# A change to a kernel

A Trainium2 kernel in raw Bass for eight cores. Each change is traced through the code before it is run; then its result is given, and at the end why.

## The inputs

From the reference program:

~~~python
kernel_name = 'mk_seq_preln_d2_jaxref_r8_fe4e90'
~~~

The reference program's inputs, by name, type and shape, before any split over the cores:

~~~text
L0_attn_hidden_states: float32 [4, 512, 256]
L0_attn_Wq: float32 [256, 2048]
L0_attn_Wk: float32 [256, 2048]
L0_attn_Wv: float32 [256, 2048]
L0_attn_conv_q: float32 [2048, 4]
L0_attn_conv_k: float32 [2048, 4]
L0_attn_conv_v: float32 [2048, 4]
L0_attn_Wf1: float32 [256, 128]
L0_attn_Wf2: float32 [128, 128]
L0_attn_Wb: float32 [256, 16]
L0_attn_A_log: float32 [16]
L0_attn_dt_bias: float32 [128]
L0_attn_Wg: float32 [256, 2048]
L0_attn_bg: float32 [2048]
L0_attn_norm_w: float32 [128]
L0_attn_Wo: float32 [2048, 256]
L0_ffn_router_w: float32 [256, 8]
L0_ffn_gate_w: float32 [8, 256, 256]
L0_ffn_up_w: float32 [8, 256, 256]
L0_ffn_down_w: float32 [8, 256, 256]
L0_ffn_shared_gate_w: float32 [256, 256]
L0_ffn_shared_up_w: float32 [256, 256]
L0_ffn_shared_down_w: float32 [256, 256]
L1_attn_Wq: float32 [256, 256]
L1_attn_bq: float32 [256]
L1_attn_Wk: float32 [256, 256]
L1_attn_bk: float32 [256]
L1_attn_Wv: float32 [256, 256]
L1_attn_bv: float32 [256]
L1_attn_Wo: float32 [256, 256]
L1_attn_bo: float32 [256]
L1_attn_slopes: float32 [16]
L1_ffn_positions: int32 [2, 128]
L1_ffn_ln1_w: float32 [256]
L1_ffn_ln2_w: float32 [256]
L1_ffn_q_w: float32 [3072, 256]
L1_ffn_kv_w: float32 [4160, 256]
L1_ffn_o_w: float32 [256, 2048]
L1_ffn_gate_w: float32 [16, 256]
L1_ffn_w1: float32 [16, 352, 256]
L1_ffn_w2: float32 [16, 256, 176]
L1_ffn_sh_gu_w: float32 [704, 256]
L1_ffn_sh_down_w: float32 [256, 352]
~~~

## The kernel

This version passes the check below. Parts that the changes do not touch are left out, as marked.

~~~python
from contextlib import ExitStack
import numpy as np
from concourse import mybir
P = 128
F32 = mybir.dt.float32
BF16 = mybir.dt.bfloat16
I32 = mybir.dt.int32
ALU = mybir.AluOpType
ACT = mybir.ActivationFunctionType
AX_X = mybir.AxisListType.X
B, T, D = 4, 512, 256
CORES = 8
PAIR = CORES // B
TPB = T // P
KC = D // P
# ... lines 16 to 18 left out
H = 16
BANK = 512
DH = 128
NG = 8
TAPS = 4
LEVELS = 7
HALF = P // 2
SMALL = 5
NEAR = 1 << SMALL
NEARS = P // NEAR
SLOTS = 4
GROUPS = H // SLOTS
CELLS = SLOTS * TPB
WIDE = SLOTS * T
# ... lines 33 to 40 left out
    def sb(name, shape, dt=F32):
        return ctx.enter_context(nc.sbuf_tensor(name, shape, dt))
    def ps(name, shape):
        return ctx.enter_context(nc.psum_tensor(name, shape, F32))
    def sem(name):
        return ctx.enter_context(nc.semaphore(name))
# ... lines 47 to 51 left out
        sb, ps, sem = pools(nc, ctx)
# ... lines 53 to 64 left out
def norm_block(nc, tag, X, XT, ident, eps, rms_weight=None, kept=None, rows_out=None, rms_eps=None,
# ... lines 66 to 68 left out
    with ExitStack() as ctx:
        sb, ps, sem = pools(nc, ctx)
# ... lines 71 to 82 left out
        bank = [ps(f"{tag}bank{t}", [P, KC, P]) for t in range(tiles)]
# ... lines 84 to 90 left out
        w_loaded = sem(tag + "w_loaded")
# ... lines 92 to 94 left out
        def _(sp):
            if rms:
                sp.dma_start(weight[:, :], rms_weight).then_inc(w_loaded, 16)
# ... lines 98 to 100 left out
        def _(dve):
# ... lines 102 to 133 left out
            if rms:
                dve.wait_ge(w_loaded, 16)
# ... lines 136 to 169 left out
class DecayWeights:
    LOADS = 5
    def __init__(self, nc, ctx, w):
        sb, ps, sem = pools(nc, ctx)
# ... lines 174 to 180 left out
    def load(self, eng):
# ... lines 182 to 185 left out
        eng.dma_start(self.dtb[:, :], w["L0_attn_dt_bias"].unsqueeze(1)).then_inc(self.loaded, 16)
        eng.dma_start(self.alog[:, :], w["L0_attn_A_log"].unsqueeze(1).broadcast_to([H, NG]).unsqueeze(2)
                      ).then_inc(self.loaded, 16)
class DeltaWeights:
    CONSTS = 4
    def __init__(self, nc, ctx, w, consts):
        sb, ps, sem = pools(nc, ctx)
# ... lines 193 to 197 left out
        self.near_eye = sb("near_eye", [P, NEAR])
        self.const_loaded = sem("const_loaded")
        self.w_loaded = sem("a_w_loaded")
        self.g_loaded = sem("g_loaded")
        self.w, self.consts = w, consts
    def load_vkq(self, eng, grp):
        for k, nm in enumerate(("Wv", "Wk", "Wq")):
            src = self.w["L0_attn_" + nm].rearrange("(c p) n -> p c n", p=P)
            eng.dma_start(self.W[:, k, :, :], src[:, :, group_columns(grp)]).then_inc(self.w_loaded, 16)
    def load_gate(self, eng, grp):
        src = self.w["L0_attn_Wg"].rearrange("(c p) n -> p c n", p=P)
        eng.dma_start(self.W[:, 3, :, :], src[:, :, group_columns(grp)]).then_inc(self.g_loaded, 16)
        eng.dma_start(self.bg[:, :], self.w["L0_attn_bg"].rearrange("(a n) -> a n", a=1)[:, group_columns(grp)]
                      .broadcast_to([P, SLOTS * DH])).then_inc(self.g_loaded, 16)
    def load_first(self, eng):
# ... lines 213 to 215 left out
        eng.dma_start(self.near_eye[:, :], self.consts["near_eye"]).then_inc(self.const_loaded, 16)
        eng.dma_start(self.nw[:, :], self.w["L0_attn_norm_w"].unsqueeze(1)).then_inc(self.const_loaded, 16)
# ... lines 218 to 220 left out
class Units:
# ... lines 222 to 225 left out
    def tile(self, x):
        return self.tiles[self.place[x] % len(self.tiles)]
    def free(self, x):
        n = self.place[x] - len(self.tiles)
        return self.taken[n] if n >= 0 else (self.written, 0)
    def full(self, x):
        return self.written, self.place[x] + 1
def delta_block(nc, X, XT, beta, ident, decay_dram, w, dw, gw):
    PRE = 3 * SLOTS
    NL = LEVELS + 2
    LOWER, UPPER = slice(0, HALF), slice(HALF, P)
    EIGHT = CELLS // 2
    with ExitStack() as ctx:
        sb, ps, sem = pools(nc, ctx)
        W, cw, nw, bg = gw.W, gw.cw, gw.nw, gw.bg
        mask, near_eye = gw.mask, gw.near_eye
        wo = sb("wo", [P, SLOTS, D])
        vkq = [sb(nm, [P, WIDE]) for nm in ("VT", "KT", "QT")]
        VT, KT, QT = vkq
        gate = sb("gate", [P, CELLS, DH])
        bv = sb("bv", [P, CELLS, DH])
# ... lines 247 to 254 stand in the diff
        Ysb = sb("Ysb", [P, CELLS, NEAR])
        B5 = sb("B5", [P, CELLS, NEAR])
        BY = sb("BY", [P, CELLS, HALF])
        Tm = sb("Tm", [P, CELLS, HALF])
        R = sb("R", [P, CELLS, P])
        Aqk = sb("Aqk", [P, CELLS, P])
        S = [sb(f"S{j}", [P, SLOTS, DH]) for j in range(2)]
# ... lines 262 to 271 left out
        brk = sb("brk", [P, CELLS])
# ... lines 273 to 283 left out
        bankY = ps("bankY", [P, BANK])
        bankD = ps("bankD", [P, BANK])
        bankT = ps("bankT", [P, BANK])
        bankZ = ps("bankZ", [P, BANK])
        P_written, Q_written, Y_written = sem("P_written"), sem("Q_written"), sem("Y_written")
        D_written, T_written, Z_written = sem("D_written"), sem("T_written"), sem("Z_written")
        const_loaded, w_loaded, g_loaded = gw.const_loaded, gw.w_loaded, gw.g_loaded
# ... lines 291 to 297 left out
        d_pool = sem("d_pool")
# ... lines 299 to 303 left out
        const_set, zero_set = sem("const_set"), sem("zero_set")
# ... lines 305 to 308 left out
        silu_done = sem("silu_done")
        gate_added, gate_done = sem("gate_added"), sem("gate_done")
        squared = sem("squared")
# ... lines 312 to 322 stand in the diff
        ysq_ready = sem("ysq_ready")
        yms_ready = sem("yms_ready")
        yms_step = sem("yms_step")
# ... lines 326 to 331 left out
        def p_units():
# ... lines 333 to 337 left out
            for g in range(GROUPS):
                more = g < GROUPS - 1
# ... lines 340 to 364 left out
        def y_units():
            order = []
            for g in range(GROUPS):
                order += [(("gate", g, b), (gate_added, TPB * g + b + 1)) for b in range(1, TPB, 2)]
                order += [(("a", g, l), (y_ready, (SMALL + 1) * g + l + 1)) for l in range(SMALL + 1)]
                order += [(("far", g, h), (far_y_ready, 2 * g + h + 1)) for h in range(2)]
                order += [(("y", g, c), (R1_ready, (TPB - 1) * g + c)) for c in range(1, TPB)]
            return order
        def d_units():
# ... lines 374 to 380 stand in the diff
        def t_units():
# ... lines 382 to 388 stand in the diff
            return order
        def z_units():
            def turn(g, c):
# ... lines 392 to 399 left out
        PU = Units(bankP, P_written, p_units())
        QU = Units(bankQ, Q_written, q_units())
        YU = Units([bankY], Y_written, y_units())
        DU = Units([bankD], D_written, d_units())
        TU = Units([bankT], T_written, t_units())
# ... lines 405 to 412 left out
        def upper(ap, s):
            return ap.rearrange("p i (n two s) -> p i n two s", two=2, s=s)[:, :, :, 1, :]
        def lower(ap, s):
            return ap.rearrange("p i (n two s) -> p i n two s", two=2, s=s)[:, :, :, 0, :]
        def flat(ap):
            return ap.rearrange("p a b -> p (a b)")
        def near(j):
            return slice(NEAR * j, NEAR * (j + 1))
        def cells(bank, n):
            return bank.rearrange("p (i n) -> p i n", n=n)
# ... lines 423 to 436 left out
        def _(sp):
# ... lines 438 to 444 left out
            def body(grp, more):
                def load_decay(k):
# ... lines 447 to 449 left out
                    elif grp and k == 0:
                        sp.wait_ge(*PU.full(("kt", grp - 1, SLOTS - 1)))
# ... lines 452 to 459 left out
                sp.wait_ge(*PU.full(("proj", grp, PRE - 1)))
                if more:
                    gw.load_vkq(sp, grp + 1)
                if grp:
                    sp.wait_ge(*PU.full(("out", grp - 1, TPB - 1)))
# ... lines 465 to 474 left out
        def _(pool):
# ... lines 476 to 485 left out
            for k in range(LEVELS):
# ... lines 487 to 494 left out
                then(nc.gpsimd.tensor_tensor(sv[:, :, 0, :], sv[:, :, 0, :],
                                             pv[:, :, 1, s - 1:s].broadcast_to([P, nb, s]), ALU.mult))
                then(nc.gpsimd.tensor_tensor(pv[:, :, 1, :], pv[:, :, 1, :],
                                             pv[:, :, 0, s - 1:s].broadcast_to([P, nb, s]), ALU.mult))
            nc.gpsimd.sem_inc(lev_ready, 1)
            def scale(k, grp):
                d = dec[:, k % 2, :]
                pool.wait_ge(dec_loaded[k % 2], loads_of(grp, k))
# ... lines 503 to 514 stand in the diff
                else:
                    nc.gpsimd.tensor_tensor(d, KT[:, :], d, ALU.mult).then_inc(scaled, 1)
            def norms(which, grp):
                pool.wait_ge(squared, 2 * SLOTS * grp + SLOTS * (which + 1))
                v = slice(which * CELLS, (which + 1) * CELLS)
                then(nc.gpsimd.tensor_scalar(ss[:, v], sq[:, v], 1e-6, None, ALU.add))
                then(nc.gpsimd.tensor_tensor(rr[:, v], ss[:, v], mhalf[:, :], ALU.pow))
                if which == 0:
                    bt = flat(beta[:, SLOTS * grp:SLOTS * (grp + 1), :])
                    if grp == 0:
                        pool.wait_ge(d_act, 5)
                    then(nc.gpsimd.tensor_tensor(brk[:, :], rr[:, v], bt, ALU.mult))
                    nc.gpsimd.tensor_tensor(cc[:, :], brk[:, :], rr[:, v], ALU.mult).then_inc(norm_ready, 1)
                else:
                    then(nc.gpsimd.tensor_scalar(rq[:, :], rr[:, v], float(DH) ** -0.5, None, ALU.mult))
                    then(nc.gpsimd.tensor_scalar(rq2[:, :], rq[:, :], 1.0 / DH, None, ALU.mult))
                    nc.gpsimd.tensor_tensor(rq2[:, :], rq2[:, :], rq[:, :], ALU.mult).then_inc(norm_ready, 1)
            def scale_y(c, grp):
# ... lines 533 to 538 left out
                nc.gpsimd.tensor_tensor(y1[c % 2][:, :, :], y1[c % 2][:, :, :],
                                        yscale[:, c, :].unsqueeze(2).broadcast_to([P, SLOTS, DH]),
                                        ALU.mult).then_inc(y_scaled, 1)
# ... lines 542 to 552 stand in the diff
                for k in (*range(4, LEVELS), LEVELS + 1, LEVELS):
                    scale(k, grp)
                pool.wait_ge(norm_ready, 2 * (grp + 1))
                for c in range(TPB):
                    scale_y(c, grp)
                    if more and c >= TPB - 2:
# ... lines 559 to 562 left out
        def _(act):
            act.wait_ge(const_loaded, 16 * gw.CONSTS)
            def tap(n, g):
                k, b = divmod(n, SLOTS)
                x = ("proj", g, n)
                act.wait_ge(*PU.full(x))
                nc.scalar.activation(vkq[k][:, b * T:(b + 1) * T], PU.tile(x)[:, :], ACT.Copy,
                                     scale=cw[:, k, SLOTS * g + b, TAPS - 1:TAPS]).then_inc(tap_done, 1)
            def silu(n, g):
                k, b = divmod(n, SLOTS)
                act.wait_ge(conv_step, (TAPS - 1) * (PRE * g + n + 1))
                v = vkq[k][:, b * T:(b + 1) * T]
                nc.scalar.activation(v, v, ACT.Silu).then_inc(silu_done, 1)
            act.wait_ge(d_f_mm, 1)
            nc.scalar.activation(FT, acc_f[:, :], ACT.Copy).then_inc(d_f_sb, 1)
            act.wait_ge(dw.loaded, 16 * dw.LOADS)
            nc.scalar.activation(rate[:, :], dw.alog[:, :], ACT.Exp).then_inc(rate_ready, 1)
            act.wait_ge(w_loaded, 48)
# ... lines 581 to 599 left out
            act.wait_ge(zero_set, 4)
            def take_y(grp, c):
                x = ("turn", grp, c)
                act.wait_ge(*ZU.full(x))
                if c >= 2:
                    act.wait_ge(*PU.full(("out", grp, c - 2)))
                nc.scalar.activation(flat(yT[c % 2][:, :, :]), bankZ[:, :], ACT.Copy,
                                     scale=nw[:, 0:1]).then_inc(yT_ready, 1)
            def body(grp, more):
                def squares(m):
                    units = norm_units(m)
                    x = ("norm", grp, m)
                    act.wait_ge(*units.full(x))
                    for i in range(4):
                        v = units.tile(x)[:, i * P:(i + 1) * P]
                        last = nc.scalar.activation(v, v, ACT.Square, accum_out=sq[:, 4 * m + i:4 * m + i + 1])
                    last.then_inc(squared, 1)
                def silu_gates(b):
# ... lines 618 to 623 stand in the diff
                    i = slice(EIGHT * h, EIGHT * (h + 1))
                    bank = QU.tile(x)[:, :].rearrange("p (i w n) -> p w i n", i=EIGHT, w=2)
                    nc.scalar.activation(B5[:, i, :], bank[:, 0], ACT.Copy)
                    nc.scalar.activation(Aqk[near(0), i, near(1)], bank[near(0), 1], ACT.Copy)
                    nc.scalar.activation(Aqk[near(2), i, near(3)], bank[near(2), 1], ACT.Copy
                                         ).then_inc(near_pairs_ready, 1)
                def take_far(b):
                    x = ("far", grp, b)
                    act.wait_ge(*QU.full(x))
                    i = slice(TPB * b, TPB * (b + 1))
                    bank = QU.tile(x)[LOWER, :].rearrange("p (i w n) -> p w i n", i=TPB, w=2)
                    nc.scalar.activation(BY[LOWER, i, :], bank[:, 0], ACT.Copy)
                    nc.scalar.activation(Aqk[LOWER, i, UPPER], bank[:, 1], ACT.Copy).then_inc(far_pairs_ready, 1)
                if grp:
                    tap(PRE - 1, grp)
                    silu(PRE - 1, grp)
                for m in range(2 * SLOTS):
                    squares(m)
                    if grp and m == 0:
# ... lines 643 to 656 stand in the diff
                last.then_inc(aqk_spread, 1)
                take_far(0)
                act.wait_ge(T_ready, SMALL * (grp + 1))
# ... lines 660 to 669 stand in the diff
                act.wait_ge(*TU.full(("join", grp)))
                for j in (0, 2):
                    last = nc.scalar.activation(R[near(j), :, near(j + 1)], cells(bankT[near(j), :], NEAR), ACT.Copy,
# ... lines 673 to 678 left out
                for h in range(2):
                    act.wait_ge(*TU.full(("far", grp, h)))
                    nc.scalar.activation(R[LOWER, EIGHT * h:EIGHT * (h + 1), UPPER], cells(bankT[LOWER, :], HALF),
                                         ACT.Copy, scale=-1.0).then_inc(r_whole, 1)
                for b in range(SLOTS):
                    x = ("kt", grp, b)
                    act.wait_ge(*PU.full(x))
                    nc.scalar.activation(flat(ktm[:, 4 * b:4 * b + 4, :]), PU.tile(x)[:, :], ACT.Copy
                                         ).then_inc(ktm_ready, 1)
                for c in range(TPB):
# ... lines 689 to 691 left out
                    act.wait_ge(*TU.full(("u", grp, c)))
# ... lines 693 to 718 left out
        def _(pe):
            def mm(out, lhsT, rhs, first=True, last=True):
                return nc.tensor.matmul(out, lhsT, rhs, start=first, stop=last)
            def project(n, g):
                k, b = divmod(n, SLOTS)
                x = ("proj", g, n)
                pe.wait_ge(*PU.free(x))
                for c in range(KC):
                    last = mm(PU.tile(x)[:, :], W[:, k, c, b * DH:(b + 1) * DH], XT[:, c, :], c == 0, c == KC - 1)
                last.then_inc(P_written, 1)
            def y_turn(grp, c):
                pe.wait_ge(*ZU.free(("turn", grp, c)))
# ... lines 731 to 734 left out
            def y_out(grp, c):
                x = ("out", grp, c)
                pe.wait_ge(yT_ready, TPB * grp + c + 1)
                pe.wait_ge(*PU.free(x))
# ... lines 739 to 745 left out
            pe.wait_ge(w_loaded, 48)
            project(0, 0)
            pe.wait_ge(d_f_sb, 1)
            mm(acc_g[:, :], dw.wf2[:, :], FT).then_inc(d_g_mm, 1)
# ... lines 750 to 756 left out
            pe.wait_ge(zero_set, 4)
            pe.wait_ge(const_loaded, 16 * gw.CONSTS)
            pe.wait_ge(d_act, 5)
            def body(grp, more):
                def gates(b):
                    units = gate_units(b)
                    x = ("gate", grp, b)
                    pe.wait_ge(*units.free(x))
# ... lines 765 to 767 left out
                def norm(m):
# ... lines 769 to 772 left out
                    pe.wait_ge(*units.free(x))
# ... lines 774 to 778 left out
                def turn_values(b):
                    x = ("vt", grp, b)
                    pe.wait_ge(*PU.free(x))
                    for i in range(4):
                        t = 4 * b + i
                        last = nc.tensor.transpose(PU.tile(x)[:, i * P:(i + 1) * P], VT[:, t * P:(t + 1) * P],
                                                   ident[:, :])
                    last.then_inc(P_written, 1)
                def tokens(t, j):
                    return slice(t * P + NEAR * j, t * P + NEAR * (j + 1))
                def diagonal():
                    x = ("diag", grp)
                    pe.wait_ge(silu_done, PRE * (grp + 1))
                    pe.wait_ge(*QU.free(x))
# ... lines 793 to 797 left out
                def pairs(l):
# ... lines 799 to 802 left out
                    pe.wait_ge(*QU.free(x))
# ... lines 804 to 810 left out
                def near_pairs(h):
                    x = ("near", grp, h)
                    pe.wait_ge(scaled, NL * grp + SMALL + 1)
                    pe.wait_ge(q_scaled, LEVELS * grp + SMALL + 1)
                    pe.wait_ge(*QU.free(x))
                    for i in range(EIGHT):
                        t = EIGHT * h + i
                        for rows_ in (LOWER, UPPER):
                            of = t * P + rows_.start
# ... lines 820 to 823 left out
                def far_pairs(b):
# ... lines 825 to 827 left out
                    pe.wait_ge(*QU.free(x))
                    for i in range(TPB):
                        of = (TPB * b + i) * P
                        out = QU.tile(x)[LOWER, i * P:(i + 1) * P]
                        last = mm(out.rearrange("p (w n) -> p w n", w=2), KQ[0][:, 0, of:of + HALF],
                                  KQ[0][:, :, of + HALF:of + P])
# ... lines 834 to 864 stand in the diff
                    pe.wait_ge(*YU.free(("a", grp, SMALL)))
                    for t in range(CELLS):
                        for j in (0, 2):
                            last = mm(bankY[near(j + 1), t * NEAR:(t + 1) * NEAR], B5[near(j), t, :], Tc[near(j), t, :])
                    last.then_inc(Y_written, 1)
                def join_b():
                    pe.wait_ge(y_ready, (SMALL + 1) * (grp + 1))
                    pe.wait_ge(R_ready, SMALL * (grp + 1))
                    pe.wait_ge(*DU.free(("join", grp)))
# ... lines 874 to 876 left out
                    pe.wait_ge(*TU.free(("join", grp)))
# ... lines 878 to 881 left out
                    last.then_inc(T_written, 1)
                def far_a(h):
                    pe.wait_ge(far_pairs_ready, SLOTS * grp + 2 * (h + 1))
                    pe.wait_ge(tm_spread, grp + 1)
                    pe.wait_ge(tm_joined, grp + 1)
                    pe.wait_ge(*YU.free(("far", grp, h)))
                    for i in range(EIGHT):
                        t = EIGHT * h + i
                        last = mm(bankY[UPPER, i * HALF:(i + 1) * HALF], BY[LOWER, t, :], Tm[LOWER, t, :])
# ... lines 891 to 897 stand in the diff
                        t = EIGHT * h + i
                        last = mm(bankT[LOWER, i * HALF:(i + 1) * HALF], BY[UPPER, t, :], R[UPPER, t, UPPER])
                    last.then_inc(T_written, 1)
                def turn_keys(b):
                    x = ("kt", grp, b)
                    pe.wait_ge(scaled, NL * grp + LEVELS + 1)
                    pe.wait_ge(*PU.free(x))
# ... lines 905 to 925 left out
                norm(4)
                norm(5)
                diagonal()
# ... lines 929 to 944 stand in the diff
                        near_pairs(0)
                        near_pairs(1)
# ... lines 947 to 952 stand in the diff
                far_a(0)
                far_a(1)
                far_b(0)
# ... lines 956 to 959 left out
                for c in range(TPB):
# ... lines 961 to 963 left out
                    if c:
                        pe.wait_ge(S_ready, (TPB - 1) * grp + c)
                        pe.wait_ge(*YU.free(("y", grp, c)))
# ... lines 967 to 977 left out
                    else:
                        pe.wait_ge(bv_ready, SLOTS * (grp + 1))
                    pe.wait_ge(*TU.free(("u", grp, c)))
# ... lines 981 to 983 left out
                    last.then_inc(T_written, 1)
# ... lines 985 to 987 left out
                    if c < TPB - 1:
                        x = ("s", grp, c)
                        pe.wait_ge(*QU.free(x))
# ... lines 991 to 994 left out
                    pe.wait_ge(*DU.free(("o", grp, c)))
                    if c == 0:
                        pe.wait_ge(aqk_spread, grp + 1)
# ... lines 998 to 1013 left out
            y_out(GROUPS - 1, TPB - 2)
            y_turn(GROUPS - 1, TPB - 1)
            y_out(GROUPS - 1, TPB - 1)
# ... lines 1017 to 1024 stand in the diff
            dve.wait_ge(const_loaded, 16 * gw.CONSTS)
            def conv_tap(n, g, j):
                k, b = divmod(n, SLOTS)
# ... lines 1028 to 1036 left out
            def conv(n, g):
                for j in range(1, TAPS):
                    conv_tap(n, g, j)
            def add_out(grp, c):
                x = ("out", grp, c)
                dve.wait_ge(*PU.full(x))
                nc.vector.tensor_tensor(X[:, c, :], PU.tile(x)[:, 0:D], X[:, c, :], ALU.add).then_inc(added, 1)
            def mean_squares(grp, c):
                dve.wait_ge(ysq_ready, SLOTS * (TPB * grp + c + 1))
                dve.wait_ge(norm_ready, 2 * (grp + 1))
# ... lines 1047 to 1071 left out
            def body(grp, more):
                dve.wait_ge(g_loaded, 32 * (grp + 1))
                def add_gates(b):
                    units = gate_units(b)
                    x = ("gate", grp, b)
                    dve.wait_ge(*units.full(x))
                    nc.vector.tensor_tensor(chunk_of(gate[:, :, :], b), cells(units.tile(x)[:, :], DH),
                                            cells(bg[:, :], DH), ALU.add).then_inc(gate_added, 1)
                def scale_q(k):
                    dve.wait_ge(dec_loaded[k % 2], loads_of(grp, k))
# ... lines 1082 to 1092 stand in the diff
                    nc.vector.tensor_tensor(Aqc[:, :, :], cells(QU.tile(x)[:, :], NEAR),
                                            near_eye[:, :].unsqueeze(1).broadcast_to([P, CELLS, NEAR]),
                                            ALU.mult).then_inc(diag_ready, 1)
                def take_pairs(l):
                    x = ("pairs", grp, l)
                    s = 1 << l
# ... lines 1099 to 1107 stand in the diff
                    dve.wait_ge(*YU.full(("a", grp, l)))
                    nc.vector.tensor_tensor(Ysb[:, :, :], cells(bankY[:, :], NEAR),
                                            cc[:, :].unsqueeze(2).broadcast_to([P, CELLS, NEAR]),
# ... lines 1111 to 1129 stand in the diff
                add_gates(0)
                if grp:
                    scale_q(0)
# ... lines 1133 to 1139 left out
                add_gates(3)
                if not grp:
                    scale_q(0)
# ... lines 1143 to 1167 stand in the diff
                    nc.vector.tensor_tensor(BY[UPPER, i, :], cells(bankY[UPPER, :], HALF),
                                            cc[UPPER, i].unsqueeze(2).broadcast_to([HALF, EIGHT, HALF]),
                                            ALU.mult).then_inc(far_y_ready, 1)
                dve.wait_ge(gate_done, TPB * (grp + 1))
                dve.wait_ge(scaled, NL * (grp + 1))
                for c in range(TPB):
                    if c:
                        dve.wait_ge(*YU.full(("y", grp, c)))
# ... lines 1176 to 1188 left out
                    if c < TPB - 1:
                        x = ("s", grp, c)
                        bank = QU.tile(x)
                        dve.wait_ge(*QU.full(x))
                        if c == 0:
                            nc.vector.tensor_copy(flat(S[0][:, :, :]), bank[:, :]).then_inc(S_ready, 1)
# ... lines 1195 to 1204 left out
                    dve.wait_ge(*DU.full(("o", grp, c)))
                    if c >= 2:
                        dve.wait_ge(*ZU.full(("turn", grp, c - 2)))
# ... lines 1208 to 1220 left out
        sb, ps, sem = pools(nc, ctx)
# ... lines 1222 to 1300 left out
        sb, ps, sem = pools(nc, ctx)
# ... lines 1302 to 1327 left out
        sb, ps, sem = pools(nc, ctx)
# ... lines 1329 to 1493 left out
        sb, ps, sem = pools(nc, ctx)
# ... lines 1495 to 1498 left out
        self.bv, self.bo = (sb("c_b" + x, [P, D]) for x in "vo")
# ... lines 1500 to 1514 left out
def alibi_block(nc, X, XT, ident, qk_dram, aw, prefetch):
# ... lines 1516 to 1525 left out
    R = 6
# ... lines 1527 to 1536 left out
    with ExitStack() as ctx:
        sb, ps, sem = pools(nc, ctx)
# ... lines 1539 to 1705 left out
        def _(act):
            def take_turn(u):
                act.wait_ge(t_written, u + 1)
                nc.scalar.activation(pT[u % PT][:, :, :], bank_t[u % 2][:, :].rearrange("p (j q) -> p j q", q=P),
                                     ACT.Copy).then_inc(t_taken[u % 2], 1)
            for u in range(UNITS + VALUE):
# ... lines 1712 to 1720 left out
                if v >= 0 and v % GU == GU - 1:
# ... lines 1722 to 1725 left out
                    nc.scalar.activation(oraw[g % 2][:, :], bank_o[g % 2][:, :], ACT.Copy).then_inc(o_taken, 1)
        @block.vector
        def _(dve):
# ... lines 1729 to 1734 left out
            def cut_part(m, step):
# ... lines 1736 to 1742 left out
                elif step == 1:
                    nc.vector.tensor_tensor(x[:, :], x[:, :], part[:, 0, :], ALU.subtract).then_inc(cut, 1)
                elif step == 2:
                    nc.vector.tensor_scalar(part[:, 1, :], x[:, :], 1.0, None, ALU.mult).then_inc(cut, 1)
                else:
                    nc.vector.tensor_tensor(part[:, 2, :], x[:, :], part[:, 1, :], ALU.subtract).then_inc(cut_done, 1)
# ... lines 1749 to 1765 left out
            def take_scores(u):
# ... lines 1767 to 1769 left out
                if u >= R:
                    dve.wait_ge(t_written, u - R + 1)
# ... lines 1772 to 1774 left out
                nc.vector.tensor_tensor_reduce(out=s[u % R][:, :], in0=bank_s[u % SB][:, :],
                                               in1=table[:, h % TABLES, off:off + T], scale=1.0, scalar=3.0e38,
                                               op0=ALU.add, op1=ALU.min,
                                               accum_out=nmax[:, u % R:u % R + 1]).then_inc(s_taken, 1)
# ... lines 1779 to 1804 left out
class LatentWeights:
    BUFFERS = 3
    def __init__(self, nc, ctx, w, consts):
        sb, ps, sem = pools(nc, ctx)
# ... lines 1809 to 1814 left out
        self.w_loaded = [sem(f"l_w_loaded{j}") for j in range(self.BUFFERS)]
        self.wo_loaded = [sem(f"l_wo_loaded{j}") for j in range(self.BUFFERS)]
    def load(self, eng, grp):
        j = grp % self.BUFFERS
        for k, (nm, first) in enumerate((("q_wT", 0), ("kv_wT", 0), ("kv_wT", H * NOPE))):
            a = first + grp * SLOTS * NOPE
            eng.dma_start(self.W[j][:, k, :, :],
                          self.w["L1_ffn_" + nm].rearrange("(c p) n -> p c n", p=P)[:, :, a:a + SLOTS * NOPE]
                          ).then_inc(self.w_loaded[j], 16)
# ... lines 1824 to 1830 left out
        for grp in range(1, self.BUFFERS):
            self.load(eng, grp)
def latent_block(nc, X, HID, XT, X_own, HID_own, ident, lw, prefetch):
# ... lines 1834 to 1849 left out
    with ExitStack() as ctx:
        sb, ps, sem = pools(nc, ctx)
        W, wo, pick, mask = lw.W, lw.wo, lw.pick, lw.mask
        mask_loaded, pick_loaded, w_loaded, wo_loaded = lw.mask_loaded, lw.pick_loaded, lw.w_loaded, lw.wo_loaded
# ... lines 1854 to 1885 left out
        def _(pe):
# ... lines 1887 to 1895 left out
            def project(x):
                kind, i = x
                bank = use(x)
                grp, a = divmod(i, TPB if kind == "v" else SLOTS)
                if a == 0:
                    pe.wait_ge(w_loaded[grp % WB], 48 * (grp // WB + 1))
                m = W[grp % WB]
                for c in range(KC):
                    flags = {"start": c == 0, "stop": c == KC - 1}
                    if kind == "q":
                        last = nc.tensor.matmul(bank[:, 0:QW], m[:, 0, c, a * NOPE:(a + 1) * NOPE],
                                                XT_own[:, c, :], **flags)
                    elif kind == "k":
                        last = nc.tensor.matmul(bank[:, :], m[:, 1, c, a * NOPE:(a + 1) * NOPE],
                                                XT[:, c, :], **flags)
                    else:
                        last = nc.tensor.matmul(bank[:, :], XT[:, c, a * P:(a + 1) * P], m[:, 2, c, :], **flags)
                last.then_inc(p_written, 1)
# ... lines 1914 to 1942 left out
            def out(h):
                grp, a = divmod(h, SLOTS)
                bank = use(("out", h))
# ... lines 1946 to 1971 left out
        def _(act):
            def copy(x):
                kind, i = x
                bank = bank_p[place[x] % 2]
# ... lines 1976 to 1986 left out
            for h in range(H):
# ... lines 1988 to 2002 left out
                nc.scalar.activation(oT[h % 2][:, :, :], bank_o[h % 2][:, :, :], ACT.Copy).then_inc(o_taken, 1)
# ... lines 2004 to 2006 left out
        def _(dve):
# ... lines 2008 to 2020 left out
            for to, of in ((HID_own, HID), (X_own, X)):
                for i in range(OWN):
                    nc.vector.tensor_copy(to[:, i, :], of[:, even[i], :]).then_inc(first_kept, 1)
# ... lines 2024 to 2029 left out
            for h in range(H):
# ... lines 2031 to 2049 left out
                bank = bank_p[place["out", h] % 2]
# ... lines 2051 to 2067 left out
        sb, ps, sem = pools(nc, ctx)
# ... lines 2069 to 2113 left out
def constants(half):
# ... lines 2115 to 2120 left out
    near_eye = (p[:, None] % NEAR == np.arange(NEAR)[None, :]).astype(np.float32)
# ... lines 2122 to 2142 left out
def layouts(x):
# ... lines 2144 to 2149 left out
    conv = [x["L0_attn_conv_" + m].reshape(H, P, TAPS).transpose(1, 0, 2) for m in "vkq"]
# ... lines 2151 to 2180 left out
    for core in range(CORES):
# ... lines 2182 to 2196 left out
    for core in range(CORES):
# ... lines 2198 to 2201 left out
~~~

## The check

Each version is built for the chip and then run in the instruction-level simulator with its race detector on. The run must end, and the outputs must be finite and agree with the reference within bounds. A version can fail by a data race, a semaphore race, a deadlock, NaN or inf, wrong values, a read of memory that it has not written, or a refusal by the build. The simulator fills memory that was never written with NaN and refuses most reads of bytes that still belong to an earlier tile. The race detector takes semaphore waits and drains, with what follows from them, as order. Queue order serves between TensorE's matmuls and transposes, except in the row-tile case below; on another engine it does not order a compute instruction's write after an earlier compute instruction's read, whatever the distance. It also counts as data races, when nothing orders them, two engines on one PSUM bank and 32-partition quadrant, reads included; two matmuls from different row tiles of one tiling mode into one bank and quadrant; and two Pool instructions in which different Q7 cores both read or both write the same 16 partitions, the cores being counted from each operand's start partition. A wait on an engine's compute instruction covers its earlier compute instructions. Most reads of SBUF or PSUM bytes last written under another tensor's name are refused, padding included.

## Change 1, to the kernel above

~~~diff
--- before.py
+++ after.py
@@ -247,8 +247,9 @@
         ktm = sb("ktm", [P, CELLS, DH])
         dec = sb("dec", [P, 2, WIDE])
         KQ = [sb(f"KQ{j}", [P, 2, WIDE]) for j in range(2)]
-        KQP = sb("KQP", [P, 2, WIDE])
+        KQP = KQ[1]
         Bc = [sb(f"Bc{l}", [P, CELLS, NEAR]) for l in range(SMALL)]
+        Bd = [sb(f"Bd{j}", [P, CELLS, P]) for j in range(2)]
         Aqc = sb("Aqc", [P, CELLS, NEAR])
         Tc = sb("Tc", [P, CELLS, NEAR])
         Rc = sb("Rc", [P, CELLS, NEAR])
@@ -312,11 +313,12 @@
         scaled, q_scaled, q_last = sem("scaled"), sem("q_scaled"), sem("q_last")
         norm_ready = sem("norm_ready")
         bv_ready, ktm_ready = sem("bv_ready"), sem("ktm_ready")
-        diag_ready, pairs_ready = sem("diag_ready"), sem("pairs_ready")
+        diag_ready, pairs_ready, b_ready = sem("diag_ready"), sem("pairs_ready"), sem("b_ready")
         near_pairs_ready, far_pairs_ready = sem("near_pairs_ready"), sem("far_pairs_ready")
         y_ready, far_y_ready = sem("y_ready"), sem("far_y_ready")
         T_ready, R_ready = sem("T_ready"), sem("R_ready")
-        aqk_spread, tm_spread, r_spread = sem("aqk_spread"), sem("tm_spread"), sem("r_spread")
+        aqk_spread, tm_spread, R_spread = sem("aqk_spread"), sem("tm_spread"), sem("R_spread")
+        Bd_spread, R_cleared = sem("Bd_spread"), sem("R_cleared")
         tm_joined, r_joined, r_whole = sem("tm_joined"), sem("r_joined"), sem("r_whole")
         R1_ready, U_ready, S_ready = sem("R1_ready"), sem("U_ready"), sem("S_ready")
         y_gated = sem("y_gated")
@@ -374,7 +376,7 @@
             order = []
             for g in range(GROUPS):
                 order += [(("gate", g, b), (gate_added, TPB * g + b + 1)) for b in range(0, TPB, 2)]
-                order += [(("t", g, l), (T_ready, SMALL * g + l + 1)) for l in range(SMALL)]
+                order += [(("t", g, l), (T_ready, SMALL * g + l + 1)) for l in range(1, SMALL)]
                 order += [(("join", g), (tm_joined, g + 1))]
                 order += [(("o", g, c), (y_gated, TPB * g + c + 1)) for c in range(TPB)]
             return order
@@ -382,7 +384,6 @@
             order = []
             for g in range(GROUPS):
                 order += [(("norm", g, m), (squared, 2 * SLOTS * g + m + 1)) for m in range(0, 2 * SLOTS, 2)]
-                order += [(("r", g, l), (R_ready, SMALL * g + l + 1)) for l in range(SMALL)]
                 order += [(("join", g), (r_joined, g + 1))]
                 order += [(("far", g, h), (r_whole, 2 * g + h + 1)) for h in range(2)]
                 order += [(("u", g, c), (U_ready, TPB * g + c + 1)) for c in range(TPB)]
@@ -503,12 +504,13 @@
                 if k < LEVELS:
                     if k >= 2:
                         pool.wait_ge(*QU.full(("pairs", grp, k - 2)))
+                    elif grp and k:
+                        pool.wait_ge(*DU.full(("o", grp - 1, TPB - 1)))
                     elif grp:
-                        pool.wait_ge(*QU.full(("near", grp - 1, 1) if k else ("far", grp - 1, SLOTS - 1)))
+                        pool.wait_ge(*QU.full(("far", grp - 1, SLOTS - 1)))
                     nc.gpsimd.tensor_tensor(KQ[k % 2][:, 0, :], KT[:, :], d, ALU.mult).then_inc(scaled, 1)
                 elif k == LEVELS:
-                    if grp:
-                        pool.wait_ge(*DU.full(("o", grp - 1, TPB - 1)))
+                    pool.wait_ge(*QU.full(("near", grp, 1)))
                     nc.gpsimd.tensor_copy(pend[:, :], d.rearrange("p (t n) -> p t n", n=P)[:, :, P - 1])
                     nc.gpsimd.tensor_tensor(KQP[:, 0, :], KT[:, :], d, ALU.mult).then_inc(scaled, 1)
                     nc.gpsimd.tensor_tensor(KQP[:, 1, :], QT[:, :], d, ALU.mult).then_inc(q_last, 1)
@@ -542,11 +544,12 @@
             pool.wait_ge(silu_done, 2 * SLOTS)
             scale(0, 0)
             def body(grp, more):
+                norms(0, grp)
                 if grp == 0:
-                    norms(0, grp)
                     scale(1, grp)
                 else:
-                    norms(0, grp)
+                    pool.wait_ge(*TU.full(("u", grp - 1, TPB - 1)))
+                    nc.gpsimd.memset(R[:, :, :], 0.0).then_inc(R_cleared, 1)
                 scale(2, grp)
                 scale(3, grp)
                 norms(1, grp)
@@ -618,6 +621,25 @@
                     act.wait_ge(gate_added, TPB * grp + b + 1)
                     v = chunk_of(gate[:, :, :], b)
                     nc.scalar.activation(v, v, ACT.Silu).then_inc(gate_done, 1)
+                def spread_b(l):
+                    k = SMALL * grp + l
+                    act.wait_ge(b_ready, k + 1)
+                    if k >= 2:
+                        act.wait_ge(*YU.full(("a", *divmod(k - 2, SMALL))))
+                    for j in range(NEARS):
+                        last = nc.scalar.activation(Bd[k % 2][near(j), :, near(j)], Bc[l][near(j), :, :], ACT.Copy)
+                    last.then_inc(Bd_spread, 1)
+                def spread_r(l):
+                    s = 1 << l
+                    act.wait_ge(R_ready, SMALL * grp + l + 1)
+                    if grp and l == 0:
+                        act.wait_ge(R_cleared, grp)
+                    for j in range(NEARS):
+                        to, of = R[near(j), :, near(j)], Rc[near(j), :, :]
+                        if l:
+                            to, of = upper(to, s), upper(of, s)
+                        last = nc.scalar.activation(to, of, ACT.Copy)
+                    last.then_inc(R_spread, 1)
                 def take_near(h):
                     x = ("near", grp, h)
                     act.wait_ge(*QU.full(x))
@@ -643,14 +665,23 @@
                         take_y(grp - 1, TPB - 1)
                 for b in range(TPB):
                     silu_gates(b)
-                if more:
-                    act.wait_ge(w_loaded, 48 * (grp + 2))
-                    for n in range(SLOTS):
-                        tap(n, grp + 1)
-                        if n:
-                            silu(n - 1, grp + 1)
+                spread_b(0)
+                spread_b(1)
+                for l in range(SMALL - 1):
+                    spread_r(l)
+                    if more and l >= 2:
+                        if l == 2:
+                            act.wait_ge(w_loaded, 48 * (grp + 2))
+                        tap(l - 2, grp + 1)
+                    if l + 2 < SMALL:
+                        spread_b(l + 2)
+                    if more and l > 2:
+                        silu(l - 3, grp + 1)
                 take_near(0)
                 take_near(1)
+                if more:
+                    tap(SMALL - 3, grp + 1)
+                    silu(SMALL - 4, grp + 1)
                 act.wait_ge(pairs_ready, SMALL * (grp + 1))
                 for j in range(NEARS):
                     last = nc.scalar.activation(Aqk[near(j), :, near(j)], Aqc[near(j), :, :], ACT.Copy)
@@ -660,10 +691,10 @@
                 nc.scalar.activation(Tm[near(0), :, near(0)], Tc[near(0), :, :], ACT.Copy)
                 nc.scalar.activation(Tm[near(1), :, near(1)], Tc[near(1), :, :], ACT.Copy).then_inc(tm_spread, 1)
                 take_far(1)
-                act.wait_ge(R_ready, SMALL * (grp + 1))
-                for j in range(NEARS):
-                    last = nc.scalar.activation(R[near(j), :, near(j)], Rc[near(j), :, :], ACT.Copy)
-                last.then_inc(r_spread, 1)
+                spread_r(SMALL - 1)
+                if more:
+                    tap(SLOTS - 1, grp + 1)
+                    silu(SLOTS - 2, grp + 1)
                 act.wait_ge(*DU.full(("join", grp)))
                 nc.scalar.activation(Tm[near(1), :, near(0)], cells(bankD[near(1), :], NEAR), ACT.Copy,
                                      scale=-1.0).then_inc(tm_joined, 1)
@@ -834,31 +865,21 @@
                     last.then_inc(Q_written, 1)
                 def merge_a(l):
                     x = ("a", grp, l)
-                    pe.wait_ge(pairs_ready, SMALL * grp + l + 1)
+                    pe.wait_ge(Bd_spread, SMALL * grp + l + 1)
                     if l:
                         pe.wait_ge(T_ready, SMALL * grp + l)
                     pe.wait_ge(*YU.free(x))
                     for t in range(CELLS):
-                        for j in range(NEARS):
-                            last = mm(bankY[near(j), t * NEAR:(t + 1) * NEAR], Bc[l][near(j), t, :],
-                                      Tc[near(j), t, :] if l else near_eye[near(j), :])
+                        last = mm(bankY[:, t * NEAR:(t + 1) * NEAR], Bd[(SMALL * grp + l) % 2][:, t, :],
+                                  Tc[:, t, :] if l else near_eye[:, :])
                     last.then_inc(Y_written, 1)
                 def merge_b(l):
                     pe.wait_ge(y_ready, (SMALL + 1) * grp + l + 1)
-                    if l:
-                        pe.wait_ge(R_ready, SMALL * grp + l)
+                    pe.wait_ge(R_spread, SMALL * grp + l)
                     pe.wait_ge(*DU.free(("t", grp, l)))
                     for t in range(CELLS):
-                        for j in range(NEARS):
-                            last = mm(bankD[near(j), t * NEAR:(t + 1) * NEAR],
-                                      Rc[near(j), t, :] if l else near_eye[near(j), :], Ysb[near(j), t, :])
+                        last = mm(bankD[:, t * NEAR:(t + 1) * NEAR], R[:, t, :], Ysb[:, t, :])
                     last.then_inc(D_written, 1)
-                    pe.wait_ge(*TU.free(("r", grp, l)))
-                    for t in range(CELLS):
-                        for j in range(NEARS):
-                            last = mm(bankT[near(j), t * NEAR:(t + 1) * NEAR], Ysb[near(j), t, :],
-                                      Rc[near(j), t, :] if l else near_eye[near(j), :])
-                    last.then_inc(T_written, 1)
                 def join_a():
                     pe.wait_ge(near_pairs_ready, 2 * (grp + 1))
                     pe.wait_ge(T_ready, SMALL * (grp + 1))
@@ -891,7 +912,7 @@
                     last.then_inc(Y_written, 1)
                 def far_b(h):
                     pe.wait_ge(far_y_ready, 2 * grp + h + 1)
-                    pe.wait_ge(r_spread, grp + 1)
+                    pe.wait_ge(R_spread, SMALL * (grp + 1))
                     pe.wait_ge(r_joined, grp + 1)
                     pe.wait_ge(*TU.free(("far", grp, h)))
                     for i in range(EIGHT):
@@ -929,16 +950,18 @@
                 pairs(0)
                 norm(6)
                 norm(7)
-                for b in range(SLOTS):
-                    turn_values(b)
                 pairs(1)
                 for l in range(SMALL):
                     merge_a(l)
-                    if more and l < SLOTS:
-                        if l == 0:
+                    if l < 2:
+                        turn_values(2 * l)
+                        turn_values(2 * l + 1)
+                    elif more:
+                        if l == 2:
                             pe.wait_ge(w_loaded, 48 * (grp + 2))
-                        project(l, grp + 1)
-                    merge_b(l)
+                        project(l - 2, grp + 1)
+                    if l:
+                        merge_b(l)
                     if l + 2 < SMALL:
                         pairs(l + 2)
                     elif l + 2 == SMALL:
@@ -947,6 +970,8 @@
                 far_pairs(0)
                 far_pairs(1)
                 join_a()
+                if more:
+                    project(SLOTS - 1, grp + 1)
                 join_b()
                 far_pairs(2)
                 far_pairs(3)
@@ -1017,8 +1042,9 @@
         @block.vector
         def _(dve):
             for l in range(SMALL):
-                last = nc.vector.memset(Bc[l][:, :, :], 0.0)
-            last.then_inc(zero_set, 1)
+                nc.vector.memset(Bc[l][:, :, :], 0.0)
+            nc.vector.memset(Bd[0][:, :, :], 0.0)
+            nc.vector.memset(Bd[1][:, :, :], 0.0).then_inc(zero_set, 1)
             nc.vector.memset(R[:, :, :], 0.0).then_inc(zero_set, 1)
             nc.vector.memset(Aqk[:, :, :], 0.0).then_inc(zero_set, 1)
             nc.vector.memset(Tm[:, :, :], 0.0).then_inc(zero_set, 1)
@@ -1082,11 +1108,19 @@
                     dve.wait_ge(silu_done, PRE * (grp + 1))
                     if k >= 2:
                         dve.wait_ge(*QU.full(("pairs", grp, k - 2)))
+                    elif grp and k:
+                        dve.wait_ge(*DU.full(("o", grp - 1, TPB - 1)))
                     elif grp:
-                        dve.wait_ge(*QU.full(("near", grp - 1, 1) if k else ("far", grp - 1, SLOTS - 1)))
+                        dve.wait_ge(*QU.full(("far", grp - 1, SLOTS - 1)))
                     s = 1 << k
                     nc.vector.tensor_tensor(up(KQ[k % 2][:, 1, :], s), up(QT[:, :], s), up(dec[:, k % 2, :], s),
                                             ALU.mult).then_inc(q_scaled, 1)
+                def take_values(b):
+                    x = ("vt", grp, b)
+                    dve.wait_ge(*PU.full(x))
+                    nc.vector.tensor_tensor(bv[:, 4 * b:4 * b + 4, :], cells(PU.tile(x)[:, :], DH),
+                                            brk[:, 4 * b:4 * b + 4].unsqueeze(2).broadcast_to([P, 4, DH]),
+                                            ALU.mult).then_inc(bv_ready, 1)
                 def take_diagonal():
                     x = ("diag", grp)
                     dve.wait_ge(*QU.full(x))
@@ -1099,9 +1133,14 @@
                     own = mask[:, l, :].unsqueeze(1).broadcast_to([P, CELLS, NEAR // 2])
                     own = own.rearrange("p i (n s) -> p i n s", s=s)
                     dve.wait_ge(*QU.full(x))
-                    dve.wait_ge(diag_ready, grp + 1)
+                    if l:
+                        dve.wait_ge(pairs_ready, SMALL * grp + l)
+                    else:
+                        dve.wait_ge(diag_ready, grp + 1)
+                    if grp:
+                        dve.wait_ge(Bd_spread, SMALL * (grp - 1) + l + 1)
                     bank = QU.tile(x)[:, :].rearrange("p (i w n s) -> p w i n s", i=CELLS, w=2, s=s)
-                    nc.vector.tensor_tensor(upper(Bc[l][:, :, :], s), bank[:, 0], own, ALU.mult)
+                    nc.vector.tensor_tensor(upper(Bc[l][:, :, :], s), bank[:, 0], own, ALU.mult).then_inc(b_ready, 1)
                     nc.vector.copy_predicated(upper(Aqc[:, :, :], s), own.bitcast(I32), bank[:, 1]
                                               ).then_inc(pairs_ready, 1)
                 def take_a(l):
@@ -1111,19 +1150,19 @@
                                             ALU.mult).then_inc(y_ready, 1)
                 def take_b(l):
                     s = 1 << l
-                    eye = near_eye[:, :].unsqueeze(1).broadcast_to([P, CELLS, NEAR])
-                    dve.wait_ge(*DU.full(("t", grp, l)))
-                    t, d = Tc[:, :, :], cells(bankD[:, :], NEAR)
+                    t = Tc[:, :, :]
                     if l:
-                        nc.vector.tensor_tensor(lower(t, s), lower(t, s), lower(d, s), ALU.subtract).then_inc(T_ready, 1)
+                        x = ("t", grp, l)
+                        dve.wait_ge(*DU.full(x))
+                        nc.vector.tensor_tensor(lower(t, s), lower(t, s), lower(cells(bankD[:, :], NEAR), s),
+                                                ALU.subtract).then_inc(T_ready, 1)
                     else:
-                        nc.vector.tensor_tensor(t, eye, d, ALU.subtract).then_inc(T_ready, 1)
-                    dve.wait_ge(*TU.full(("r", grp, l)))
-                    r, d = Rc[:, :, :], cells(bankT[:, :], NEAR)
-                    if l:
-                        nc.vector.tensor_tensor(upper(r, s), upper(r, s), upper(d, s), ALU.subtract).then_inc(R_ready, 1)
-                    else:
-                        nc.vector.tensor_tensor(r, eye, d, ALU.subtract).then_inc(R_ready, 1)
+                        dve.wait_ge(y_ready, (SMALL + 1) * grp + 1)
+                        nc.vector.tensor_tensor(t, near_eye[:, :].unsqueeze(1).broadcast_to([P, CELLS, NEAR]),
+                                                Ysb[:, :, :], ALU.subtract).then_inc(T_ready, 1)
+                    dve.wait_ge(T_ready, SMALL * grp + l + 1)
+                    dve.wait_ge(R_spread, SMALL * grp + l)
+                    nc.vector.transpose(flat(Rc[:, :, :]), flat(t)).then_inc(R_ready, 1)
                 if grp:
                     mean_squares(grp - 1, TPB - 1)
                     conv(PRE - 1, grp)
@@ -1143,25 +1182,24 @@
                     scale_q(1)
                 take_diagonal()
                 take_pairs(0)
-                dve.wait_ge(norm_ready, 2 * grp + 1)
-                for b in range(SLOTS):
-                    x = ("vt", grp, b)
-                    dve.wait_ge(*PU.full(x))
-                    nc.vector.tensor_tensor(bv[:, 4 * b:4 * b + 4, :], cells(PU.tile(x)[:, :], DH),
-                                            brk[:, 4 * b:4 * b + 4].unsqueeze(2).broadcast_to([P, 4, DH]),
-                                            ALU.mult).then_inc(bv_ready, 1)
                 scale_q(2)
                 take_pairs(1)
+                dve.wait_ge(norm_ready, 2 * grp + 1)
                 for l in range(SMALL):
                     take_a(l)
-                    if more and l:
-                        conv(l - 1, grp + 1)
                     take_b(l)
                     if l + 3 < LEVELS:
                         scale_q(l + 3)
+                    if l < 2:
+                        take_values(2 * l)
+                        take_values(2 * l + 1)
+                    elif more:
+                        conv(l - 2, grp + 1)
                     if l + 2 < SMALL:
                         take_pairs(l + 2)
                 take_a(SMALL)
+                if more:
+                    conv(SLOTS - 1, grp + 1)
                 for h in range(2):
                     dve.wait_ge(*YU.full(("far", grp, h)))
                     i = slice(EIGHT * h, EIGHT * (h + 1))
~~~

### Trace

1. Hunks in order.
 - Buffers: `KQP` becomes `KQ[1]`; two `Bd` tiles `[P,16,128]` appear.
 - Semaphores: `b_ready`, `Bd_spread`, `R_cleared` are new; `r_spread` becomes `R_spread`.
 - Unit lists: D loses `("t",g,0)`, T loses every `("r",g,l)`.
 - Pool: `scale` waits change for KQ[1]; `memset` of `R` is added for `grp >= 1`.
 - ACT: `spread_b`, `spread_r` added; taps and silus interleaved.
 - PE: merges use full 128-row operands; `merge_b(0)` and the bankT half go; value turns and projections move.
 - DVE: `Bd` memsets; `take_values`; new waits in `take_pairs`; `take_b` transposes `Tc` into `Rc`.

2. Space. `KQP` was 2*2048*4 = 16384 bytes per partition. Each `Bd` is 16*128*4 = 8192, two make 16384. Growth is zero. Three semaphores are added; the existing count cannot be formed from the printed lines.

3. Is the algebra kept? Old `merge_b` computed D = Rc^T·Ysb and T = Ysb^T·Rc, so Rc was always the blockwise transpose of Tc. At l = 0, Rc was the eye, so D = Ysb; the new `near_eye - Ysb` equals it. `Bd` holds `Bc` in block (j,j) and zeros elsewhere, so `Bd^T·Tc` gives per 32 rows the old product. The same holds for `R[:, t, :]` if its off-diagonal blocks are zero. PE matmuls are still one column range each with start and stop, so no accumulation crosses the shared bank.

4. `nc.vector.transpose(flat(Rc), flat(t))` on [128,512]. The Trainium skill's VectorE page says the DVE transpose works on independent 32×32 blocks, SBUF to SBUF. Block (j,t) stays in place, which is exactly Rc[near(j),t,:] = Tc[near(j),t,:]^T. Its timing table names bf16; it does not say fp32 is refused. That leaves a small build risk.

5. Does `spread_r` copying only `upper` columns for l > 0 miss anything? T changes at lower columns and rows whose bit l is 1, since T is block diagonal in 2^l. Transposed, R changes at upper columns, which the old code also assumed (`upper(r, s)`). At l = 0 the whole block is written. Values agree.

6. Off-diagonal zeros in `R`. Group 0: DVE memset. ACT waits `zero_set, 4`; the increments are Bd[1], R, Aqk, Tm, still four, and Bd[0] is covered as earlier on the engine. Later groups: the join writes `R[near(j),near(j+1)]` and far writes `R[LOWER,UPPER]`, so a clear is needed. Pool waits `TU.full(("u", grp-1, 3))`, then memsets and increments; ACT `spread_r(0)` waits `R_cleared >= grp`: group 1 needs 1, group 3 needs 3. The u matmul's own waits are partly left out, but it is the consumer of the finished `R`. No later printed reader of old `R` exists.

7. `merge_b(l)` reads R at `R_spread >= 5*grp+l`, so the spread of l-1 is complete: l=1 needs 1, l=4 needs 4. Could `spread_r(l)` overwrite R under `merge_b(l)`? It waits `R_ready`, incremented by a transpose after `DU.full(("t",l))`, hence after that matmul group. Ordered.

8. `Rc` and `Tc` on DVE. The transpose waits `T_ready >= 5*grp+l+1` (its own producer) and `R_spread >= 5*grp+l` (the previous reader of Rc). Does the next in-place update of Tc race with the transpose's read? Chain: transpose → `R_ready` → `spread_r(l)` → `R_spread` → `merge_b(l+1)` → `D_written` → `DU.full`. That orders it. Across groups, join_b waits `R_ready` 5 and later DVE waits carry that.

9. `Ysb`: `take_b(0)` waits `y_ready, 6*grp+1` before reading on the same engine. The next write, `take_a(1)`, follows the `T_ready` wait that covers that read. For l ≥ 1, `merge_b(l)` reads Ysb and `DU.full` precedes the next write.

10. `Bd`: `spread_b` for k >= 2 waits `YU.full(("a", *divmod(k-2,5)))`. k=2 gives (0,0); k=5 gives (0,3), the same parity slot; k=19 gives (3,2). merge_a selects slot `(5*grp+l)%2`, matching. `Bc[l]` is rewritten only after `Bd_spread >= 5*(grp-1)+l+1`, its only printed reader now being ACT. Its initial memset lost nothing: DVE's first pair write follows a PE unit behind `zero_set, 4`.

11. KQ[1] as KQP. Pool order is 4, 5, 6, 8, 7. k=5 fills KQ[1] for near pairs; k=7 waits `QU.full(("near", grp, 1))`, the last such read, and near pairs waited `q_scaled` and `scaled`, so DVE's write is ordered too. Next group, k=1 on Pool and DVE waits `DU.full(("o", grp-1, 3))`, the last PE use, which covers earlier PE reads. For Pool, is that a cycle? The printed loop does `scale_y(3)` before the tail step, and that already depends on o(3). Which half of KQ[.,1] `pairs` reads is left out; `far_pairs` reads only upper halves, and old bytes there are finite.

12. Unit orders. D: gate, t1..t4, join, o; PE issues merge_b 1..4, join_b. T: norms, join, far, u; join now frees on norm 6's `squared`. P: vt0..3 then proj 0..3 stay in relative order; the list's middle is left out.

13. Deadlock, by hand.
 - l=0: ACT does spread_b 0, 1; PE merge_a0, vt0, vt1, pairs2; DVE a0, b0 (R_ready 1), scale_q3 (pairs1 written), values 0, 1, pairs2. ACT spread_r0, then spread_b2 with b_ready 3.
 - l=1: merge_a1 needs Bd 2 and T 1; vt2, vt3 need bv 1, 2, even with two P banks; merge_b1 needs R_spread 1. DVE then values 2, 3, pairs3.
 - l=2: project 0 before merge_b2; DVE b2 gives R_ready 3; ACT spread_r2, tap 0, so conv 0 runs, then take_pairs4, then spread_b4. ACT's tap 0 precedes spread_b4, so no circle.
 - l=3: project 1, merge_b3, near 0, 1 (pairs 3 and 4 taken). ACT spread_r3, tap 1, silu 0; DVE conv 1.
 - l=4: project 2 needs at most conv 0 or its like; merge_b4 needs R_spread 4. ACT take_near 0, 1, tap 2, silu 1; DVE conv 2.
 - After: far 0, 1, join_a, project 3; DVE take_a(5), then conv 3; ACT take_far 0, 1 and spread_r4 precede tap 3, and far 0, 1 precede project 3 on PE. join_b then proceeds.
 All waits are met.

14. Moved taps. tap(0,grp+1) overwrites VT columns; it waits P_written for proj 0, issued after all four value turns, so the transposes have read VT. `take_values` reads brk behind `norm_ready, 2*grp+1`; `take_a` reads cc behind the same wait.

15. `take_pairs` adds `pairs_ready` as its own wait on Aqc; at l=0 it keeps `diag_ready`. Each new semaphore has one incrementing engine, so no wait is met by differing increments.

16. PSUM: bankY and bankD are written by full-array matmuls behind YU.free and DU.free, and read by DVE behind full. The join's 32-row tiles come after a wait on the preceding unit's reader. No two engines meet on one bank.

17. Weighing. Nothing on the page fails. The riskiest access is the shared use of `R` as merge operand, needing zeros off the diagonal; `act.wait_ge(R_cleared, grp)` with `TU.full(("u", grp-1, TPB-1))` closes it. Residual doubt is the fp32 transpose and the omitted P order. The forecast is a pass.

Verdict before the run: it passes the check (chance of passing: 80 in 100).

### Result

The version passed the check. It also gave the right result on a Trainium2 chip.

## Why change 1 passed

A near version failed with a data race:

~~~text
RaceCondition: Serialization hazard (Pool instruction with Q7 core 4 writing SBUF partitions 64-79 then Pool instruction with Q7 core 0 writing SBUF partitions 64-79): the earlier instruction is Pool instruction #73 and engine Pool is only synchronized with Pool instructions through #72 when the current instruction issues; two Q7 cores both reading, or both writing, the same 16 SBUF partitions at the same time can corrupt data and hang the Pool engine (seen on trn2 hardware). Make the Pool engine wait for the earlier instruction's completion before it issues the current one.
Earlier instruction:
[cut]
~~~

From that version to this one:

~~~diff
--- before.py
+++ after.py
@@ -550,7 +550,5 @@
                 else:
                     pool.wait_ge(*TU.full(("u", grp - 1, TPB - 1)))
-                    for j in (0, 2):
-                        nc.gpsimd.memset(R[near(j), :, near(j + 1)], 0.0)
-                    nc.gpsimd.memset(R[LOWER, :, UPPER], 0.0).then_inc(R_cleared, 1)
+                    nc.gpsimd.memset(R[:, :, :], 0.0).then_inc(R_cleared, 1)
                 scale(2, grp)
                 scale(3, grp)
@@ -635,4 +633,6 @@
                     s = 1 << l
                     act.wait_ge(R_ready, SMALL * grp + l + 1)
+                    if grp and l == 0:
+                        act.wait_ge(R_cleared, grp)
                     for j in range(NEARS):
                         to, of = R[near(j), :, near(j)], Rc[near(j), :, :]
@@ -877,6 +877,4 @@
                     pe.wait_ge(y_ready, (SMALL + 1) * grp + l + 1)
                     pe.wait_ge(R_spread, SMALL * grp + l)
-                    if grp:
-                        pe.wait_ge(R_cleared, grp)
                     pe.wait_ge(*DU.free(("t", grp, l)))
                     for t in range(CELLS):
~~~

The riskiest place is the new Pool instruction that clears `R`. `nc.gpsimd.memset(R[:, :, :], 0.0)` starts at partition 0, so core k takes the same 16 partitions as in the full-width Pool operations around it.

The near version instead cleared blocks. With j = 2, `R[near(j), :, near(j + 1)]` starts at partition 64, so core 0 writes 64-79. That fits the message's later instruction. The earlier one, core 4 on 64-79, must be a write starting at 0 and reaching past 64. It is likely the `cc` write closing `norms(0, grp)`; the message's pair is cut. Pool was synchronized only through #72, and the `TU.full` wait does not cover that write. The deciding rule comes from the check and the message: two Q7 cores writing the same 16 partitions need a completion wait between them.

The full clear also covers the diagonal blocks, which the partial clears left alone. Hence `act.wait_ge(R_cleared, grp)` before `spread_r(0)`: without it ACT's copy and the clear would be unordered (not run). `merge_b` is then covered through `R_spread`. The clear itself follows `TU.full(("u", grp - 1, TPB - 1))`.

The trace in hindsight. The forecast was right. Step 6 decided it, with step 7: the clear, `R_cleared` and `R_spread` are traced with correct counts.



The trace never tested the new memset against its Pool neighbours for Q7 cores, which is where the near version failed; its start at partition 0 closes that. Step 11 (`scale_y(3)` depending on o(3), the last PE use), step 12 (the P order) and step 13 (two P banks) rested on left-out lines. The passing run shows no deadlock in the simulator, and the build accepted the fp32 transpose of step 4. The right result on the chip supports that transpose there too.

To carry over. When a change adds a Pool write to part of a tile's partitions, count the Q7 cores from the operand's start partition and compare with the preceding unwaited Pool writes. If the write is widened to start at 0, check that the writers of the newly covered bytes wait for it.
